# A change to a kernel

A Trainium2 kernel in raw Bass. Each change is traced through the code before it is run; then its result is given, and at the end why.

## The inputs

From the reference program:

~~~python
kernel_name = 'mk_xattn_ffn_d1_seqx_r8_817af8'
~~~

The reference program's inputs, by name, type and shape:

~~~text
x: float32 [8, 256, 128]
ctx_1024: float32 [8, 256, 128]
L0_xattn_Wi_w: float32 [8, 384]
L0_xattn_Wi_b: float32 [8]
L0_xattn_Wf_w: float32 [8, 384]
L0_xattn_Wf_b: float32 [8]
L0_xattn_gn_w: float32 [128]
L0_xattn_gn_b: float32 [128]
L0_ffn_router_w: float32 [128, 8]
L0_ffn_w1: float32 [8, 128, 128]
L0_ffn_w2: float32 [8, 128, 128]
L0_ffn_shared_gate_up: float32 [128, 256]
L0_ffn_shared_down: float32 [128, 128]
L0_ffn_shared_gate_w: float32 [128, 1]
~~~

## The kernel

This version passes the check below. Parts that the changes do not touch are left out, as marked.

~~~python
import numpy as np
from contextlib import ExitStack
import concourse.bass as bass
from concourse import mybir
B, S, D = 8, 256, 128
H, HD = 8, 16
E = 8
P = 128
C = 64
NT = B * S // P
TPB = S // P
NC = S // C
VW = HD + 1
HW = H * VW
BH = B * H
GRP = 4
NG = NT // GRP
HB = B // 2
HR = HB * H
EPS = 1e-5
NEG = -1e30
K_ID, K_BLK, K_TRI, K_IOTA, K_ONE, K_EPS, K_HALF = 0, 128, 136, 200, 208, 209, 210
K_MASK = K_HALF + 16
K_COLS = K_MASK + H * VW
def xattn_moe(nc, x_d, ctx_d, wi_d, wf_d, bi_d, bf_d, gnw_d, gnb_d, router_d, gate_d, w1_d, w2_d, gu_d,
# ... lines 26 to 29 left out
    with ctx:
# ... lines 31 to 35 left out
        sel = sb("sel", [64, E + 1, P], f16)
        xs = sb("xs", [P, NT, D])
# ... lines 38 to 53 left out
        w1 = sb("w1", [P, E + 2, D])
        w12 = sb("w12", [P, 2, E + 2, D], f16)
        w2 = sb("w2", [P, E + 1, D])
        wr = sb("wr", [P, E + 1])
        wr2 = sb("wr2", [P, 2, E + 1], f16)
        st1 = sb("st1", [P, NT, 6])
# ... lines 60 to 69 left out
        mm = sb("mm", [BH, S])
# ... lines 71 to 78 left out
        mb = sb("mb", [P, 2, TPB, H, C])
# ... lines 80 to 88 left out
        sq = sb("sq", [P, TPB * H, HD])
        vs = sb("vs", [P, TPB * H])
        ve = sb("ve", [P, TPB * H])
        rstd = sb("rstd", [P, TPB * H])
# ... lines 93 to 124 left out
        neghalf = const[:, K_HALF:K_HALF + 16]
        bank = [ctx.enter_context(nc.psum_tensor(f"bank{i}", [P, 512], f32)) for i in range(8)]
# ... lines 127 to 131 left out
        consts_in, gatew_in, gn_in, ffn_in = sem("consts_in"), sem("gatew_in"), sem("gn_in"), sem("ffn_in")
        x_in = [sem(f"x_in{g}") for g in range(NG)]
        ctx_in = [sem(f"ctx_in{g}") for g in range(NG)]
        m_out, m_in, q_in, out_done = sem("m_out"), [sem("m_in0"), sem("m_in1")], \
# ... lines 136 to 138 left out
        qT_done, kT_done, qT_hi, kT_hi, qT_lo, kT_lo = (sem(n) for n in (
            "qT_done", "kT_done", "qT_hi", "kT_hi", "qT_lo", "kT_lo"))
        qT_copied = sem("qT_copied")
# ... lines 142 to 145 left out
        m_ready, negR_ready, md_ready, fac_ready = sem("m_ready"), sem("negR_ready"), sem("md_ready"), \
            sem("fac_ready")
        tokT_done, tok_ready = sem("tokT_done"), sem("tok_ready")
        w1_hi, w1_lo = sem("w1_hi"), sem("w1_lo")
        dve_chain, pool_chain = sem("dve_chain"), sem("pool_chain")
        expo0_ready = sem("expo0_ready")
        kw_ready, expo_ready, decay_ready, xg_ready = sem("kw_ready"), sem("expo_ready"), \
            sem("decay_ready"), sem("xg_ready")
        scores_done, ct_ready, ct_hi, ct_lo = sem("scores_done"), sem("ct_ready"), sem("ct_hi"), sem("ct_lo")
        state_done, cst_ready, intra_done, inter_done, y_ready = sem("state_done"), sem("cst_ready"), \
            sem("intra_done"), sem("inter_done"), sem("y_ready")
        vc_ready, back_copied, cT_hi = sem("vc_ready"), sem("back_copied"), sem("cT_hi")
        yw_ready, sq_ready, ve_ready, rstd_ready = sem("yw_ready"), sem("sq_ready"), sem("ve_ready"), \
            sem("rstd_ready")
# ... lines 160 to 174 left out
        def store(sp, b):
            sp.wait_ge(ob_ready, b + 1)
            sp.dma_start(o_v[:, b * TPB:(b + 1) * TPB, :], ob[:, b % 2]).then_inc(out_done[b % 2], 16)
        def normalise(dve, g):
            dve.wait_ge(rstd1_ready, g + 1)
            for t in range(g * GRP, (g + 1) * GRP):
# ... lines 181 to 186 stand in the diff
                tok[:, T_G + t, b, :].rearrange("p (h o) -> p h o", o=1).to_broadcast([P, H, C]), ALU.add)
        def minus_m(eng, k, ts):
            ddf = dd[:, k, ts].rearrange("p t h i -> p (t h i)")
            return eng.tensor_tensor(ddf, ddf, mb[:, k, ts].rearrange("p t h i -> p (t h i)"), ALU.subtract)
        def ct_low(eng, k):
            return eng.tensor_tensor(
                ct2[:, k, 1].rearrange("p t h i -> p (t h i)"), ct[:, k].rearrange("p t h i -> p (t h i)"),
                ct2[:, k, 0].rearrange("p t h i -> p (t h i)"), ALU.subtract)
# ... lines 195 to 197 left out
        def _(sp):
            def tiles(g):
                a = g * GRP
                sp.dma_start(xs[:, a:a + GRP, :], x_v[:, a:a + GRP, :]).then_inc(x_in[g], 16)
                sp.dma_start(cx[:, a:a + GRP, :], c_v[:, a:a + GRP, :]).then_inc(ctx_in[g], 16)
            tiles(0)
            sp.dma_start(const[:, :], const_d).then_inc(consts_in, 16)
            tiles(1)
            sp.dma_start(wg[0:H, :], wi_d).then_inc(gatew_in, 16)
            sp.dma_start(wg[H:2 * H, :], wf_d).then_inc(gatew_in, 16)
            sp.dma_start(bi[:, :], bi_d).then_inc(gatew_in, 16)
            sp.dma_start(bf[:, :], bf_d).then_inc(gatew_in, 16)
            tiles(2)
# ... lines 211 to 223 stand in the diff
                sp.wait_ge(qT_hi, g + 1)
                sp.wait_ge(qT_lo, g + 1)
                if b >= 2:
                    sp.wait_ge(scores_done, TPB * (b - 1))
                for h in range(H):
# ... lines 229 to 260 stand in the diff
            for b in range(B - 2, B):
                store(sp, b)
            for k in range(2):
                sp.wait_ge(out_done[k], 16 * (B // 2))
        @block.gpsimd
        def _(pool):
            G = nc.gpsimd
            G.memset(v2[:, 0, :, :, HD:VW], 1.0).then_inc(ones_set, 1)
            G.memset(v2[:, 1, :, :, HD:VW], 0.0).then_inc(ones_set, 1)
            G.memset(wk[:, :, :], 0.0).then_inc(ones_set, 1)
            G.memset(wq[:, 0:C], 0.0).then_inc(ones_set, 1)
            G.memset(ti[0:C, 0, :, :], 0.0).then_inc(ones_set, 1)
            G.memset(cT2[:, :], 0.0).then_inc(ones_set, 1)
            G.memset(qblk[:, 1].rearrange("p a h s -> p (a h s)").bitcast(f32), 0.0).then_inc(zeros_set, 1)
            pool.wait_ge(consts_in, 16)
            def inverse_root(g):
                pool.wait_ge(var1_ready, g + 1)
                s = slice(g * GRP, (g + 1) * GRP)
                G.tensor_tensor(rs1[:, s], ve1[:, s], neghalf[:, 0:GRP], ALU.pow).then_inc(rstd1_ready, 1)
            def values_low(g):
                pool.wait_ge(v_hi, g + 1)
                a = slice(g * GRP, (g + 1) * GRP)
                G.tensor_tensor(v2[:, 1, a, :, 0:HD], vc[:, a].rearrange("p t (h d) -> p t h d", h=H),
                                v2[:, 0, a, :, 0:HD], ALU.subtract).then_inc(v_lo, 1)
            def masked_g(b):
                if b >= 2:
                    pool.wait_ge(ct_ready, TPB * (b - 1))
                if b == HB:
                    pool.wait_ge(tok_ready, 2)
                for t in range(TPB if b >= 1 else 1):
                    ins = mask_tile(G, b, t)
                ins.then_inc(pool_chain, 1)
            def exponent(b):
                k = b % 2
                pool.wait_ge(pool_chain, b + 1)
                pool.wait_ge(m_in[k], 32 * (b // 2 + 1))
                minus_m(G, k, slice(0, TPB if b >= 1 else 1)).then_inc(expo_ready, 1)
            def weighted_values(b):
                k = b % 2
                pool.wait_ge(vc_ready, b * TPB // GRP + 1)
                if b >= 2:
                    pool.wait_ge(state_done, b - 1)
                for v in range(4):
                    a = b * TPB + (1 if v == 3 else 0)
                    G.tensor_tensor(
                        kw[:, k, v, :, 0:HD], vc[:, a].rearrange("p (h d) -> p h d", h=H),
                        tok[:, T_WK + v, b, :].rearrange("p (h o) -> p h o", o=1).to_broadcast([P, H, HD]),
                        ALU.mult)
                G.tensor_copy(kw[:, k, :, :, HD], tok[:, T_WK:T_WK + 4, b, :]).then_inc(kw_ready, 1)
            def residual_bias(b):
                if b >= 2:
                    pool.wait_ge(x2_ready, b - 1)
                for t in range(TPB):
                    ins = G.tensor_tensor(xg[:, b % 2, t], xs[:, b * TPB + t], gnb[:, :], ALU.add)
                ins.then_inc(xg_ready, 1)
            def times_weight(b):
                pool.wait_ge(y_ready, b + 1)
                if b >= 1:
                    pool.wait_ge(x2_ready, b)
# ... lines 320 to 326 stand in the diff
                pool.wait_ge(back_copied, b + 1)
                G.tensor_tensor(ob[:, b % 2], ob[:, b % 2], x2[:, b % 2], ALU.add).then_inc(ob_ready, 1)
# ... lines 329 to 361 stand in the diff
                finish(b)
        @block.scalar
        def _(act):
            A = nc.scalar
            A.preload_act_table_set("natural_log_exp_and_others")
            def values_high(g):
                act.wait_ge(vc_ready, g + 1)
                a = slice(g * GRP, (g + 1) * GRP)
                A.copy(v2[:, 0, a, :, 0:HD], vc[:, a].rearrange("p t (h d) -> p t h d", h=H)).then_inc(v_hi, 1)
            def ctx_high(g):
                s = slice(g * GRP * P, (g + 1) * GRP * P)
                act.wait_ge(kT_done, g + 1)
                A.copy(kT2[:, 0, s], CBANK[g][:, :]).then_inc(kT_hi, 1)
            def q_high(g):
# ... lines 376 to 381 stand in the diff
                act.wait_ge(gatew_in, 64)
                act.wait_ge(gateT_done, hf + 1)
                A.activation(absf[r, :], bank[6][r, S:2 * S], ACT.Abs, bias=bf[r, :]).then_inc(abs_ready, 1)
                act.wait_ge(abs_ready, hf + 1)
                A.activation(ef[r, :], absf[r, :], ACT.Exp, scale=-1.0).then_inc(act_chain, 1)
                act.wait_ge(act_chain, hf + 1)
                A.activation(lf[r, :], ef[r, :], ACT.Ln, bias=one[r, :]).then_inc(ln_ready, 1)
            def factors(hf):
                r = slice(hf * HR, (hf + 1) * HR)
                act.wait_ge(negR_ready, hf + 1)
                for n in range(NC - 1):
                    A.activation(wk[r, n, 0:(n + 1) * C], gg[r, 0:(n + 1) * C], ACT.Exp,
                                 bias=negR[r, n:n + 1])
                    A.activation(wq[r, (n + 1) * C:(n + 2) * C], mm[r, (n + 1) * C:(n + 2) * C],
                                 ACT.Exp, bias=mm[r, (n + 1) * C - 1:(n + 1) * C], scale=-1.0)
                act.wait_ge(md_ready, hf + 1)
                A.activation(em[r, :], md[r, :], ACT.Exp, scale=-1.0).then_inc(fac_ready, 1)
            def decay(b):
                act.wait_ge(expo_ready, b + 1)
                if b == 0:
                    act.wait_ge(expo0_ready, 1)
                f = dd[:, b % 2].rearrange("p t h i -> p (t h i)")
                A.activation(f, f, ACT.Exp).then_inc(decay_ready, 1)
            def ct_high(b):
                k = b % 2
                act.wait_ge(ct_ready, TPB * (b + 1))
                if b >= 2:
                    act.wait_ge(intra_done, TPB * (b - 1))
                A.copy(ct2[:, k, 0].rearrange("p t h i -> p (t h i)"),
                       ct[:, k].rearrange("p t h i -> p (t h i)")).then_inc(ct_hi, 1)
            def xn_high(b):
                act.wait_ge(xnT_done, b + 1)
                A.copy(xnT2[:, 0], pX[:, 0:S]).then_inc(xnT_hi, 1)
            def router_exp(b):
                act.wait_ge(lm_ready, b + 1)
                A.activation(ex[:, :, :], lm[:, :, :], ACT.Exp).then_inc(ex_ready, 1)
            def silu(b, s):
                n = HSESS * b + s
                act.wait_ge(hid_done, n + 1)
                if n >= 2:
                    act.wait_ge(hc_ready, n - 1)
                w = 2 * S if s < HSESS - 1 else S
                A.activation(hh[:, n % 2].rearrange("p e s -> p (e s)")[:, 0:w], pH[n % 2][:, 0:w],
                             ACT.Silu).then_inc(silu_ready, 1)
            ctx_high(0)
# ... lines 427 to 445 stand in the diff
                A.copy(cT2[0:E + 1, :], pX[0:E + 1, S:2 * S]).then_inc(cT_hi, 1)
            def experts_sum(b):
                act.wait_ge(down_done, HSESS * (b + 1))
                A.copy(yT[:, :], pY[:, 0:S]).then_inc(yT_ready, 1)
            def back_copy(b):
                act.wait_ge(back_done, b + 1)
# ... lines 452 to 488 stand in the diff
            experts_sum(B - 1)
            back_copy(B - 1)
        @block.tensor
        def _(pe):
            PAIR = ((0, 0), (1, 0), (0, 1))
            pe.wait_ge(consts_in, 16)
            def turn_ctx(g):
                pe.wait_ge(ctx_in[g], 16)
                for t in range(GRP):
                    ins = pe.transpose(CBANK[g][:, t * P:(t + 1) * P], cx[:, g * GRP + t], ident)
                ins.then_inc(kT_done, 1)
            def turn_q(g):
                pe.wait_ge(q_ready, g + 1)
                for t in range(GRP):
                    ins = pe.transpose(QBANK[g][:, t * P:(t + 1) * P], q[:, g * GRP + t, :], ident)
                ins.then_inc(qT_done, 1)
            def gates(g):
                pe.wait_ge(qT_lo, g + 1)
                pe.wait_ge(kT_lo, g + 1)
                for t in range(g * GRP, (g + 1) * GRP):
                    o = bank[4][:, t * 16:(t + 1) * 16]
                    s = slice(t * P, (t + 1) * P)
                    for j, src in enumerate((qT2, kT2)):
                        for i, (u, v) in enumerate(PAIR):
                            ins = pe.matmul(o, src[:, u, s], wg2[:, v, j],
                                            start=(i + j == 0), stop=(i == 2 and j == 1))
                return ins
            def turn_gates(hf):
                n = hf + 1
                pe.wait_ge(gtok_ready, n)
                for i in range(2):
                    for t in range(TPB):
                        ins = pe.transpose(bank[6][0:n * HR, (i * TPB + t) * P:(i * TPB + t + 1) * P],
                                           gtok[:, i, t, 0:n * HB].rearrange("p b h -> p (b h)"), ident)
                ins.then_inc(gateT_done, 1)
            def turn_factors(hf):
                r = slice(hf * HR, (hf + 1) * HR)
                pe.wait_ge(fac_ready, hf + 1)
                pe.wait_ge(md_ready, hf + 1)
                if hf:
                    pe.wait_ge(tok_ready, hf)
                parts = [gg[r, 0:P], gg[r, P:S], em[r, 0:P], em[r, P:S], wq[r, 0:P], wq[r, P:S],
                         wk[r, 0, 0:P], wk[r, 1, 0:P], wk[r, 2, 0:P], wk[r, 2, P:S]]
                for i, part in enumerate(parts):
                    ins = pe.transpose(bank[7][:, i * HR:(i + 1) * HR], part, ident[r, r])
                ins.then_inc(tokT_done, 1)
# ... lines 535 to 540 stand in the diff
                    for half in range(2):
                        n = 2 * t + half
                        a = b * S + n * C
                        ins = pe.matmul(pS[t][half * C:(half + 1) * C, :], kT2[:, u, a:a + C],
                                        qblk[:, k, v, :, n * C:(n + 1) * C],
                                        start=(i == 0), stop=(i == 2))
                ins.then_inc(scores_done, 1)
            def states(b):
                k = b % 2
                pe.wait_ge(kw_ready, b + 1)
                if b >= 1:
                    pe.wait_ge(y_ready, b)
                pe.matmul(pC[:, 0:3 * HW], cx[:, b * TPB], kw[:, k, 0:3].rearrange("p n h v -> p (n h v)"),
                          start=True, stop=False)
                pe.matmul(pC[:, 2 * HW:3 * HW], cx[:, b * TPB + 1], kw[:, k, 3].rearrange("p h v -> p (h v)"),
                          start=False, stop=True).then_inc(state_done, 1)
            def intra(b, t, hs):
                k = b % 2
                if t == 0 and hs[0] == 0:
                    pe.wait_ge(ct_lo, b + 1)
                    pe.wait_ge(v_lo, b * TPB // GRP + 1)
                    if b >= 1:
                        pe.wait_ge(y_ready, b)
# ... lines 564 to 573 left out
            def inter(b):
                k = b % 2
                pe.wait_ge(cst_ready, b + 1)
                for n in range(1, NC):
                    t, half = n // 2, n % 2
# ... lines 579 to 582 left out
            def xn_turn(b):
                pe.wait_ge(xn_ready, b + 1)
                pe.wait_ge(ct_ready, TPB * min(b + 2, B))
                for t in range(TPB):
                    ins = pe.transpose(pX[:, t * P:(t + 1) * P], xn[:, t], ident)
                ins.then_inc(xnT_done, 1)
            def logits(b):
                pe.wait_ge(xnT_lo, b + 1)
                for t in range(TPB):
                    s = slice(t * P, (t + 1) * P)
                    for i, (u, v) in enumerate(PAIR):
                        ins = pe.matmul(pX[:, S + t * (E + 1):S + (t + 1) * (E + 1)], xnT2[:, u, s], wr2[:, v],
                                        start=(i == 0), stop=(i == 2))
                ins.then_inc(logits_done, 1)
            def comb_turn(b):
                pe.wait_ge(comb_ready, b + 1)
                for t in range(TPB):
                    ins = pe.transpose(pX[0:E + 1, S + t * P:S + (t + 1) * P], comb[:, t], ident)
                ins.then_inc(combT_done, 1)
            def hidden(b, s):
# ... lines 603 to 612 left out
            def weights(b, s):
# ... lines 614 to 622 left out
            def down(b, s):
# ... lines 624 to 627 left out
                for j in range(2 if s < HSESS - 1 else 1):
                    e = 2 * s + j
                    ins = pe.matmul(pY[:, 0:S], w2[:, e], hc[:, n % 2, j], start=(e == 0), stop=(e == E))
# ... lines 631 to 648 left out
            gates(0)
            gates(1).then_inc(gates_done, 1)
            turn_gates(0)
            turn_q(2)
            scores(0, 0)
# ... lines 654 to 719 stand in the diff
            V = nc.vector
            chain = [0]
            def step(ins):
                chain[0] += 1
                ins.then_inc(dve_chain, 1)
                return chain[0]
            def settle(n=None):
                dve.wait_ge(dve_chain, chain[0] if n is None else n)
            def link(ins):
                step(ins)
                settle()
            def over(ap, n):
                m = ap.shape[1]
                return ap.rearrange("p (m o) -> p m o", o=1).to_broadcast([ap.shape[0], m, n])
# ... lines 734 to 751 stand in the diff
                dve.wait_ge(gates_done, hf + 1)
                src = bank[4][:, 0:2 * H * NT].rearrange("p (b t g h) -> p b t g h", b=B, t=TPB, g=2)
                bs = slice(hf * HB, (hf + 1) * HB)
                for i in range(2):
                    for t in range(TPB):
                        ins = V.tensor_copy(gtok[:, i, t, bs], src[:, bs, t, i, :])
                ins.then_inc(gtok_ready, 1)
            def gate_rows(hf):
                r = slice(hf * HR, (hf + 1) * HR)
                gi, gf = bank[6][r, 0:S], bank[6][r, S:2 * S]
                dve.wait_ge(abs_ready, hf + 1)
                dve.wait_ge(gatew_in, 64)
                link(V.tensor_scalar(mf[r, :], gf, bf[r, :], 0.0, ALU.add, ALU.min))
                dve.wait_ge(ln_ready, hf + 1)
                link(V.tensor_tensor_scan(csum[r, :], mf[r, :], lf[r, :], 0.0, ALU.add, ALU.subtract))
                link(V.scalar_tensor_tensor(gg[r, :], gi, bi[r, :], csum[r, :], ALU.add, ALU.subtract))
                V.tensor_tensor_scan(mm[r, :], gg[r, :], gg[r, :], -3e38, ALU.max, ALU.max)\
                    .then_inc(m_ready, 1)
                dve.wait_ge(m_ready, hf + 1)
                V.tensor_scalar(negR[r, :], mm[r, C - 1::C], -1.0, None, ALU.mult).then_inc(negR_ready, 1)
                V.tensor_tensor(md[r, :], csum[r, :], mm[r, :], ALU.add).then_inc(md_ready, 1)
            def token_factors(hf):
                dve.wait_ge(tokT_done, hf + 1)
                V.tensor_copy(tok[:, :, hf * HB:(hf + 1) * HB].rearrange("p i b h -> p i (b h)"),
                              bank[7][:, 0:10 * HR].rearrange("p (i r) -> p i r", i=10)).then_inc(tok_ready, 1)
                dve.wait_ge(tok_ready, hf + 1)
            def centre(g):
                dve.wait_ge(ctx_in[g], 16)
                hs, a = slice(g * GRP * H, (g + 1) * GRP * H), slice(g * GRP, (g + 1) * GRP)
                x = cx[:, a].rearrange("p t (h d) -> p (t h) d", h=H)
                link(V.tensor_reduce(vsum[:, hs], x, AX.X, ALU.add))
# ... lines 783 to 818 stand in the diff
                dve.wait_ge(scores_done, TPB * b + t + 1)
                V.scalar_tensor_tensor(ct[:, k, t].rearrange("p h i -> p (h i)"), pS[t][:, :],
                                       HD ** -0.5, dd[:, k, t].rearrange("p h i -> p (h i)"),
                                       ALU.mult, ALU.mult).then_inc(ct_ready, 1)
            def states(b):
                dve.wait_ge(state_done, b + 1)
                if b >= 2:
                    dve.wait_ge(inter_done, b - 1)
                V.tensor_tensor(cst[:, b % 2].rearrange("p n h v -> p n (h v)"),
                                pC[:, 0:3 * HW].rearrange("p (n m) -> p n m", n=3),
                                mask.rearrange("p (o m) -> p o m", o=1).to_broadcast([P, 3, HW]),
                                ALU.mult).then_inc(cst_ready, 1)
            def sums(b):
                dve.wait_ge(inter_done, b + 1)
                step(V.tensor_tensor(ti[C:P, 0], pC[C:P, 0:HW].rearrange("p (h v) -> p h v", h=H),
                                     over(tok[C:P, T_WQ, b, :], VW), ALU.mult))
                link(V.tensor_tensor(ti[:, 1], pC[:, HW:2 * HW].rearrange("p (h v) -> p h v", h=H),
                                     over(tok[:, T_WQ + 1, b, :], VW), ALU.mult))
                dve.wait_ge(intra_done, TPB * (b + 1))
                V.tensor_tensor(y[:, :].rearrange("p t h v -> p (t h v)"), pP[:, 0:2 * HW],
                                ti[:, :].rearrange("p t h v -> p (t h v)"), ALU.add).then_inc(y_ready, 1)
            def variance(b):
                dve.wait_ge(sq_ready, b + 1)
                link(V.tensor_reduce(vs[:, :], sq[:, :, :], AX.X, ALU.add))
                V.scalar_tensor_tensor(ve[:, :], vs[:, :], 1.0 / HD, den2[:, :, :].rearrange("p t h -> p (t h)"),
                                       ALU.mult, ALU.add).then_inc(ve_ready, 1)
            def group_norm(b):
                k = b % 2
                dve.wait_ge(rstd_ready, b + 1)
# ... lines 848 to 863 left out
            def layer_norm(b):
                dve.wait_ge(rs2_ready, b + 1)
                if b >= 1:
                    dve.wait_ge(xnT_done, b)
                for t in range(TPB):
                    ins = V.tensor_scalar(xn[:, t], x2[:, b % 2, t], mv2[:, t, 0:1], rs2[:, t:t + 1],
                                          ALU.subtract, ALU.mult)
                ins.then_inc(xn_ready, 1)
            def xn_low(b):
                dve.wait_ge(xnT_hi, b + 1)
                V.tensor_tensor(xnT2[:, 1], pX[:, 0:S], xnT2[:, 0], ALU.subtract).then_inc(xnT_lo, 1)
            def den_low(b):
                dve.wait_ge(y_ready, b + 1)
                return step(V.scalar_tensor_tensor(den[:, :, :], y[:, :, :, HD], -1.0,
                                                   tok[:, T_EM:T_EM + TPB, b, :], ALU.mult, ALU.max))
            def den_high(n):
                settle(n)
                return step(V.tensor_tensor(den[:, :, :], y[:, :, :, HD], den[:, :, :], ALU.max))
            def den_guard(n):
                settle(n)
                return step(V.tensor_scalar(den[:, :, :], den[:, :, :], 1e-6, None, ALU.add))
            def den_square(n):
                settle(n)
                return step(V.scalar_tensor_tensor(den2[:, :, :], den[:, :, :], EPS, den[:, :, :],
                                                   ALU.mult, ALU.mult))
            def route(f, b):
# ... lines 890 to 925 left out
            def cT_low(b):
                dve.wait_ge(cT_hi, b + 1)
                V.tensor_tensor(cT2[32:32 + E + 1, :], pX[0:E + 1, S:2 * S], cT2[0:E + 1, :], ALU.subtract)\
                    .then_inc(cT_ready, 1)
            def weigh(b, s):
# ... lines 931 to 939 left out
                else:
                    link(V.tensor_tensor(up[:, :], pH[n % 2][:, S:2 * S], hh[:, n % 2, 0], ALU.mult))
                    V.tensor_tensor(hc[:, n % 2, 0], pB[:, 0:S], up[:, :], ALU.mult).then_inc(hc_ready, 1)
            def low_half(b):
                dve.wait_ge(ct_hi, b + 1)
                if b >= 2:
                    dve.wait_ge(intra_done, TPB * (b - 1))
                ct_low(V, b % 2).then_inc(ct_lo, 1)
            for t in range(TPB):
# ... lines 949 to 995 stand in the diff
    c[:, K_ID:K_ID + P] = np.eye(P)
    c[p, K_BLK + p // HD] = 1
    c[:, K_TRI:K_TRI + C] = np.where(np.arange(C)[None, :] < (p % C)[:, None], NEG, 0)
    c[:, K_IOTA:K_IOTA + E] = np.arange(E)
    c[:, K_ONE] = 1
    c[:, K_EPS] = EPS
    c[:, K_HALF:K_HALF + 16] = -0.5
    for h in range(H):
        c[h * HD:(h + 1) * HD, K_MASK + h * VW:K_MASK + (h + 1) * VW] = HD ** -0.5
    sel = np.zeros((64, E + 1, P), np.float16)
    for e in range(E + 1):
        sel[e, e] = 1
        sel[32 + e, e] = 1
    return c, sel
def kernel(**inputs):
# ... lines 1011 to 1016 left out
    const, sel = constants()
# ... lines 1018 to 1029 left out
    args.append(nc.dram_tensor("m_scratch", (NC, BH, C), _mybir.dt.float32, kind="Internal").ap())
# ... lines 1031 to 1034 left out
~~~

## The check

Each version is built for the chip and then run in the instruction-level simulator with its race detector on. The run must end, and the outputs must be finite and agree with the reference within bounds. A version can fail by a data race, a semaphore race, a deadlock, NaN or inf, wrong values, a read of memory that it has not written, or a refusal by the build. The simulator fills memory that was never written with NaN and refuses most reads of bytes that still belong to an earlier tile.

## Change 1, to the kernel above

~~~diff
--- before.py
+++ after.py
@@ -181,6 +181,19 @@
                 ins = nc.vector.tensor_scalar(q[:, t], xs[:, t], mv1[:, t, 0:1], rs1[:, t:t + 1],
                                               ALU.subtract, ALU.mult)
             ins.then_inc(q_ready, 1)
+        def m_copy(eng, hf):
+            r = slice(hf * HR, (hf + 1) * HR)
+            eng.wait_ge(m_ready, hf + 1)
+            eng.dma_start(m_scratch[:, r, :].rearrange("n r i -> r n i"),
+                          mm[r, :].rearrange("r (n i) -> r n i", n=NC)).then_inc(m_out, 16)
+        def m_rows(eng, b):
+            if b >= 2:
+                eng.wait_ge(decay_ready, b - 1)
+            for half in range(2):
+                src = m_scratch[half::2, b * H:(b + 1) * H, :].rearrange("(o t) h i -> o t (h i)", o=1)\
+                    .to_broadcast([C, TPB, H * C])
+                eng.dma_start(mb[half * C:(half + 1) * C, b % 2].rearrange("p t h i -> p t (h i)"),
+                              src).then_inc(m_in[b % 2], 16)
         def mask_tile(eng, b, t):
             return eng.tensor_tensor(
                 dd[:, b % 2, t], tri.rearrange("p (o i) -> p o i", o=1).to_broadcast([P, H, C]),
@@ -211,13 +224,6 @@
             tiles(3)
             sp.dma_start(gnw[:, :], gnw_d).then_inc(gn_in, 16)
             sp.dma_start(gnb[:, :], gnb_d).then_inc(gn_in, 16)
-            sp.dma_start(w1[:, 0:E, :], w1_d.rearrange("e d f -> d e f")).then_inc(ffn_in, 16)
-            sp.dma_start(w1[:, E:E + 2, :], gu_d.rearrange("d (g f) -> d g f", g=2)).then_inc(ffn_in, 16)
-            sp.dma_start(w2[:, 0:E, :], w2_d.rearrange("e f d -> f e d")).then_inc(ffn_in, 16)
-            sp.dma_start(w2[:, E, :], down_d).then_inc(ffn_in, 16)
-            sp.dma_start(wr[:, 0:E], router_d).then_inc(ffn_in, 16)
-            sp.dma_start(wr[:, E:E + 1], gate_d).then_inc(ffn_in, 16)
-            sp.dma_start(sel[:, :, :], sel_d).then_inc(ffn_in, 16)
             def q_planes(b):
                 g = b * TPB // GRP
                 sp.wait_ge(zeros_set, 2)
@@ -229,32 +235,22 @@
                     r = slice(h * HD, (h + 1) * HD)
                     sp.dma_start(qblk[r, b % 2, :, h, :], qT2[r, :, b * S:(b + 1) * S])\
                         .then_inc(q_in[b % 2], 16)
-            def m_rows(b):
-                if b >= 2:
-                    sp.wait_ge(decay_ready, b - 1)
-                for half in range(2):
-                    src = m_scratch[half::2, b * H:(b + 1) * H, :].rearrange("(o t) h i -> o t (h i)", o=1)\
-                        .to_broadcast([C, TPB, H * C])
-                    sp.dma_start(mb[half * C:(half + 1) * C, b % 2].rearrange("p t h i -> p t (h i)"),
-                                 src).then_inc(m_in[b % 2], 16)
-            def m_copy(hf):
-                r = slice(hf * HR, (hf + 1) * HR)
-                sp.wait_ge(m_ready, hf + 1)
-                sp.dma_start(m_scratch[:, r, :].rearrange("n r i -> r n i"),
-                             mm[r, :].rearrange("r (n i) -> r n i", n=NC)).then_inc(m_out, 16)
             q_planes(0)
-            m_copy(0)
-            sp.wait_ge(m_out, 16)
-            m_rows(0)
-            m_rows(1)
             q_planes(1)
+            sp.dma_start(w1[:, 0:E, :], w1_d.rearrange("e d f -> d e f")).then_inc(ffn_in, 16)
+            sp.dma_start(w1[:, E:E + 2, :], gu_d.rearrange("d (g f) -> d g f", g=2)).then_inc(ffn_in, 16)
+            sp.dma_start(w2[:, 0:E, :], w2_d.rearrange("e f d -> f e d")).then_inc(ffn_in, 16)
+            sp.dma_start(w2[:, E, :], down_d).then_inc(ffn_in, 16)
+            sp.dma_start(wr[:, 0:E], router_d).then_inc(ffn_in, 16)
+            sp.dma_start(wr[:, E:E + 1], gate_d).then_inc(ffn_in, 16)
+            sp.dma_start(sel[:, :, :], sel_d).then_inc(ffn_in, 16)
             for b in range(B):
                 if b == 1:
-                    m_copy(1)
+                    m_copy(sp, 1)
                 if b + 2 < B:
                     if b + 2 == HB:
                         sp.wait_ge(m_out, 32)
-                    m_rows(b + 2)
+                    m_rows(sp, b + 2)
                     q_planes(b + 2)
                 if b >= 2:
                     store(sp, b - 2)
@@ -320,7 +316,10 @@
                 G.tensor_tensor(yw[:, :, :].rearrange("p t (h d) -> p t h d", h=H), y[:, :, :, 0:HD],
                                 gnw[:, :].rearrange("p (o h d) -> p o h d", o=1, h=H)
                                 .to_broadcast([P, TPB, H, HD]), ALU.mult).then_inc(yw_ready, 1)
-            def inverse_root2(b):
+            def head_root(b):
+                pool.wait_ge(ve_ready, b + 1)
+                G.tensor_tensor(rstd[:, :], ve[:, :], neghalf, ALU.pow).then_inc(rstd_ready, 1)
+            def token_root(b):
                 pool.wait_ge(ve2_ready, b + 1)
                 G.tensor_tensor(rs2[:, :], ve2[:, :], neghalf[:, 0:TPB], ALU.pow).then_inc(rs2_ready, 1)
             def finish(b):
@@ -329,33 +328,40 @@
             inverse_root(0)
             inverse_root(1)
             inverse_root(2)
+            pool.wait_ge(gn_in, 32)
+            residual_bias(0)
             inverse_root(3)
             pool.wait_ge(tok_ready, 1)
             masked_g(0)
             exponent(0)
             weighted_values(0)
+            values_low(0)
             masked_g(1)
-            values_low(0)
             exponent(1)
             weighted_values(1)
-            pool.wait_ge(gn_in, 32)
-            residual_bias(0)
+            times_weight(0)
+            head_root(0)
+            residual_bias(1)
             pool.wait_ge(w1_hi, 1)
             G.tensor_tensor(w12[:, 1], w1[:, :, :], w12[:, 0], ALU.subtract).then_inc(w1_lo, 1)
-            for b in range(B):
+            token_root(0)
+            masked_g(2)
+            exponent(2)
+            values_low(1)
+            weighted_values(2)
+            for b in range(1, B):
                 if b + 2 < B:
                     masked_g(b + 2)
                     exponent(b + 2)
                 times_weight(b)
                 if b + 1 < B:
                     residual_bias(b + 1)
-                pool.wait_ge(ve_ready, b + 1)
-                G.tensor_tensor(rstd[:, :], ve[:, :], neghalf, ALU.pow).then_inc(rstd_ready, 1)
+                head_root(b)
                 if b >= 2:
                     finish(b - 2)
                 if b + 2 < B:
                     weighted_values(b + 2)
-                inverse_root2(b)
+                token_root(b)
                 if b % 2 == 0 and b // 2 + 1 < NG:
                     values_low(b // 2 + 1)
             for b in range(B - 2, B):
@@ -376,6 +382,8 @@
                 s = slice(g * GRP * P, (g + 1) * GRP * P)
                 act.wait_ge(qT_done, g + 1)
                 A.copy(qT2[:, 0, s], QBANK[g][:, :]).then_inc(qT_hi, 1)
+            def q_copy(g):
+                s = slice(g * GRP * P, (g + 1) * GRP * P)
                 A.copy(qT[:, s], QBANK[g][:, :]).then_inc(qT_copied, 1)
             def softplus(hf):
                 r = slice(hf * HR, (hf + 1) * HR)
@@ -427,19 +435,24 @@
             q_high(0)
             ctx_high(1)
             q_high(1)
+            q_copy(0)
+            q_copy(1)
             ctx_high(2)
             softplus(0)
+            m_copy(act, 0)
+            factors(0)
+            act.wait_ge(m_out, 16)
+            m_rows(act, 0)
+            m_rows(act, 1)
             q_high(2)
-            factors(0)
-            act.wait_ge(ffn_in, 16 * 7)
-            A.copy(w12[:, 0], w1[:, :, :]).then_inc(w1_hi, 1)
+            q_copy(2)
             ctx_high(3)
-            q_high(3)
             decay(0)
             act.wait_ge(ones_set, 6)
             values_high(0)
             ct_high(0)
-            softplus(1)
+            q_high(3)
+            q_copy(3)
             decay(1)
             def cT_high(b):
                 act.wait_ge(combT_done, b + 1)
@@ -452,37 +465,41 @@
                 if b >= 2:
                     act.wait_ge(out_done[b % 2], 16 * (b // 2))
                 A.copy(ob[:, b % 2].rearrange("p t d -> p (t d)"), pY[:, 0:S]).then_inc(back_copied, 1)
-            for b in range(B + 1):
+            def square(b):
+                act.wait_ge(y_ready, b + 1)
+                A.activation(sq[:, :, :], y[:, :, :, 0:HD].rearrange("p t h d -> p (t h) d"), ACT.Square)\
+                    .then_inc(sq_ready, 1)
+            square(0)
+            ct_high(1)
+            act.wait_ge(ffn_in, 16 * 7)
+            A.copy(w12[:, 0], w1[:, :, :]).then_inc(w1_hi, 1)
+            values_high(1)
+            softplus(1)
+            xn_high(0)
+            factors(1)
+            decay(2)
+            for b in range(1, B + 1):
                 f = b - 1
                 if f >= 1:
                     experts_sum(f - 1)
                 if b < B:
-                    act.wait_ge(y_ready, b + 1)
-                    A.activation(sq[:, :, :], y[:, :, :, 0:HD].rearrange("p t h d -> p (t h) d"), ACT.Square)\
-                        .then_inc(sq_ready, 1)
-                if b == 0:
-                    factors(1)
+                    square(b)
+                router_exp(f)
+                A.preload_act_table_set("silu_and_others")
                 if f >= 1:
                     back_copy(f - 1)
-                if f >= 0:
-                    router_exp(f)
-                    A.preload_act_table_set("silu_and_others")
-                if f >= 0:
-                    silu(f, 0)
-                    cT_high(f)
-                    silu(f, 1)
+                silu(f, 0)
+                cT_high(f)
+                silu(f, 1)
                 if b + 1 < B:
                     ct_high(b + 1)
-                if f >= 0:
-                    silu(f, 2)
+                silu(f, 2)
                 if b % 2 == 0 and b // 2 + 1 < NG:
                     values_high(b // 2 + 1)
-                if f >= 0:
-                    silu(f, 3)
-                    silu(f, 4)
-                if 1 <= b < B:
+                silu(f, 3)
+                silu(f, 4)
+                if b < B:
                     A.preload_act_table_set("natural_log_exp_and_others")
-                if b < B:
                     xn_high(b)
                 if b + 2 < B:
                     decay(b + 2)
@@ -535,6 +552,9 @@
             def scores(b, t):
                 k = b % 2
                 pe.wait_ge(q_in[k], 16 * H * (b // 2 + 1))
+                if b == 0:
+                    pe.wait_ge(qT_copied, t + 1)
+                    pe.wait_ge(qT_lo, t + 1)
                 if b >= 1:
                     pe.wait_ge(ct_ready, TPB * (b - 1) + t + 1)
                 for i, (u, v) in enumerate(PAIR):
@@ -654,66 +674,68 @@
             scores(0, 1)
             turn_factors(0)
             turn_ctx(3)
+            pe.wait_ge(qT_lo, 3)
+            pe.wait_ge(qT_copied, 3)
+            states(0)
+            scores(1, 0)
+            scores(1, 1)
+            inter(0)
+            intra(0, 0, range(H))
+            intra(0, 1, range(H))
             turn_q(3)
-            pe.wait_ge(qT_lo, 3)
-            states(0)
+            states(1)
             gates(2)
             gates(3).then_inc(gates_done, 1)
             turn_gates(1)
-            inter(0)
-            intra(0, 0, range(H))
-            intra(0, 1, range(H))
-            for b in range(B + 1):
+            inter(1)
+            intra(1, 0, range(H))
+            intra(1, 1, range(H))
+            xn_turn(0)
+            turn_factors(1)
+            logits(0)
+            pe.wait_ge(w1_lo, 1)
+            pe.wait_ge(qT_copied, NG)
+            for b in range(1, B + 1):
                 f = b - 1
                 ahead = b + 1 < B
-                if b == 0:
-                    turn_factors(1)
-                if b == 1:
-                    pe.wait_ge(w1_lo, 1)
-                    pe.wait_ge(tok_ready, 2)
-                if f >= 0:
-                    hidden(f, 0)
-                    hidden(f, 1)
+                hidden(f, 0)
+                hidden(f, 1)
                 if f >= 1:
                     back(f - 1)
                 if ahead:
                     scores(b + 1, 0)
-                if f >= 0:
-                    comb_turn(f)
+                comb_turn(f)
                 if ahead:
                     states(b + 1)
-                if f >= 0:
-                    hidden(f, 2)
-                    weights(f, 0)
+                hidden(f, 2)
+                if b == 1:
+                    pe.wait_ge(tok_ready, 2)
+                weights(f, 0)
                 if ahead:
                     scores(b + 1, 1)
-                if f >= 0:
-                    weights(f, 1)
-                    down(f, 0)
-                    hidden(f, 3)
-                    weights(f, 2)
-                    down(f, 1)
-                    hidden(f, 4)
+                weights(f, 1)
+                down(f, 0)
+                hidden(f, 3)
+                weights(f, 2)
+                down(f, 1)
+                hidden(f, 4)
                 if ahead:
                     inter(b + 1)
-                if f >= 0:
-                    weights(f, 3)
-                    down(f, 2)
+                weights(f, 3)
+                down(f, 2)
                 if ahead:
                     intra(b + 1, 0, LOW)
                 if b < B:
                     xn_turn(b)
                 if ahead:
                     intra(b + 1, 0, HIGH)
-                if f >= 0:
-                    weights(f, 4)
-                    down(f, 3)
+                weights(f, 4)
+                down(f, 3)
                 if ahead:
                     intra(b + 1, 1, range(H))
                 if b < B:
                     logits(b)
-                if f >= 0:
-                    down(f, 4)
+                down(f, 4)
             back(B - 1)
         @block.vector
         def _(dve):
@@ -734,18 +756,22 @@
             def stats(g):
                 dve.wait_ge(x_in[g], 16)
                 for t in range(g * GRP, (g + 1) * GRP):
-                    step(V.bn_stats(st1[:, t], xs[:, t]))
-                settle()
+                    ins = step(V.bn_stats(st1[:, t], xs[:, t]))
+                return ins
+            def moments(g, n):
+                settle(n)
                 for t in range(g * GRP, (g + 1) * GRP):
                     step(V.bn_aggr(mv1[:, t], st1[:, t]))
                 settle()
                 s = slice(g * GRP, (g + 1) * GRP)
                 V.tensor_scalar(ve1[:, s], mv1[:, s, 1], EPS, None, ALU.add).then_inc(var1_ready, 1)
-            def low(g):
+            def ctx_low(g):
                 s = slice(g * GRP * P, (g + 1) * GRP * P)
                 dve.wait_ge(kT_hi, g + 1)
                 V.tensor_tensor(kT2[:, 1, s], CBANK[g][:, :], kT2[:, 0, s], ALU.subtract).then_inc(kT_lo, 1)
-                dve.wait_ge(qT_copied, g + 1)
+            def q_low(g):
+                s = slice(g * GRP * P, (g + 1) * GRP * P)
+                dve.wait_ge(qT_hi, g + 1)
                 V.tensor_tensor(qT2[:, 1, s], QBANK[g][:, :], qT2[:, 0, s], ALU.subtract)\
                     .then_inc(qT_lo, 1)
             def gate_tokens(hf):
@@ -783,36 +809,36 @@
                 V.scalar_tensor_tensor(vc[:, a].rearrange("p t (h d) -> p (t h) d", h=H), over(vsum[:, hs], HD),
                                        -1.0 / HD, x, ALU.mult, ALU.add).then_inc(vc_ready, 1)
             V.memset(qblk[:, 0].rearrange("p a h s -> p (a h s)").bitcast(f32), 0.0).then_inc(zeros_set, 1)
-            stats(0)
-            stats(1)
+            moments(0, stats(0))
+            moments(1, stats(1))
             normalise(dve, 0)
             normalise(dve, 1)
-            low(0)
+            ctx_low(0)
+            q_low(0)
             dve.wait_ge(wgT_done, 1)
             link(V.tensor_copy(wgT[:, :, :].rearrange("p i g -> p (i g)"), bank[5][:, 0:48]))
             step(V.tensor_copy(wgs[:, 0], wgT[:, 0]))
             link(V.tensor_tensor(wgs[:, 1], wgT[:, 1], wgT[:, 2], ALU.add))
             link(V.tensor_copy(wg2[:, 0], wgs[:, :, :]))
             V.tensor_tensor(wg2[:, 1], wgs[:, :, :], wg2[:, 0], ALU.subtract).then_inc(wg_split, 1)
-            low(1)
-            stats(2)
+            ctx_low(1)
+            q_low(1)
+            n = stats(2)
             gate_tokens(0)
+            moments(2, n)
+            ctx_low(2)
+            gate_rows(0)
+            centre(0)
             normalise(dve, 2)
-            gate_rows(0)
-            low(2)
-            stats(3)
-            normalise(dve, 3)
+            n = stats(3)
             token_factors(0)
-            link(mask_tile(V, 0, 1))
+            step(mask_tile(V, 0, 1))
+            moments(3, n)
+            q_low(2)
+            settle()
             dve.wait_ge(m_in[0], 32)
             minus_m(V, 0, slice(1, 2)).then_inc(expo0_ready, 1)
-            centre(0)
-            low(3)
-            centre(1)
-            gate_tokens(1)
-            dve.wait_ge(ffn_in, 16 * 7)
-            link(V.tensor_copy(wr2[:, 0], wr[:, :]))
-            link(V.tensor_tensor(wr2[:, 1], wr[:, :], wr2[:, 0], ALU.subtract))
+            normalise(dve, 3)
             def scores_decay(b, t):
                 k = b % 2
                 dve.wait_ge(decay_ready, b + 1)
@@ -949,47 +975,55 @@
                 scores_decay(0, t)
             low_half(0)
             states(0)
+            ctx_low(3)
+            centre(1)
+            sums(0)
+            den_square(den_guard(den_high(den_low(0))))
+            variance(0)
+            for t in range(TPB):
+                scores_decay(1, t)
+            q_low(3)
+            states(1)
+            low_half(1)
+            gate_tokens(1)
+            group_norm(0)
             gate_rows(1)
-            for b in range(B + 1):
+            layer_norm(0)
+            dve.wait_ge(ffn_in, 16 * 7)
+            link(V.tensor_copy(wr2[:, 0], wr[:, :]))
+            link(V.tensor_tensor(wr2[:, 1], wr[:, :], wr2[:, 0], ALU.subtract))
+            xn_low(0)
+            for b in range(1, B + 1):
                 f = b - 1
                 ahead = b + 1 < B
                 if b < B:
                     sums(b)
-                if f >= 0:
-                    route(f, b)
-                else:
-                    den_square(den_guard(den_high(den_low(b))))
+                route(f, b)
                 if b < B:
                     variance(b)
-                if f >= 0:
-                    cT_low(f)
-                if b == 0:
+                cT_low(f)
+                if b == 1:
                     token_factors(1)
                 if ahead:
                     scores_decay(b + 1, 0)
-                if f >= 0:
-                    weigh(f, 0)
+                weigh(f, 0)
                 if ahead:
                     scores_decay(b + 1, 1)
                     states(b + 1)
-                if f >= 0:
-                    weigh(f, 1)
+                weigh(f, 1)
                 if b < B:
                     group_norm(b)
-                if f >= 0:
-                    weigh(f, 2)
+                weigh(f, 2)
                 if ahead:
                     low_half(b + 1)
                 if b < B:
                     layer_norm(b)
-                if f >= 0:
-                    weigh(f, 3)
+                weigh(f, 3)
                 if b % 2 == 1 and b // 2 + 2 < NG:
                     centre(b // 2 + 2)
                 if b < B:
                     xn_low(b)
-                if f >= 0:
-                    weigh(f, 4)
+                weigh(f, 4)
 def constants():
     c = np.zeros((P, K_COLS), np.float32)
     p = np.arange(P)
~~~

### Trace

1. Hunks in order.
- `m_copy` and `m_rows` become shared helpers with an engine argument: m_scratch, mm, mb, `m_out`, `m_in`.
- SP: the seven `ffn_in` loads move behind `q_planes(1)`; m_copy(0), m_rows(0) and m_rows(1) leave SP.
- Pool: `head_root` and `token_root` are split out; batch 0 is peeled; `residual_bias(0)` and `values_low(0)` move earlier, `values_low(1)` ahead of the loop.
- ACT: `q_copy` is split from `q_high`; m_copy(0) and m_rows(0), (1) are issued there; batch 0 is peeled; `router_exp` goes ahead of `back_copy`.
- PE: scores(0,t) wait `qT_copied` and `qT_lo`; batch 1 attention moves ahead of the loop; turn_q(3), gates(2) and gates(3) move later; the `tok_ready` 2 wait moves to weights(0,0).
- DVE: `stats` is split from `moments`, `low` into `ctx_low` and `q_low`; `q_low` waits `qT_hi` instead of `qT_copied`; batch 0 is peeled.

2. Does moving the m DMAs to ACT break `m_out`? ACT issues m_copy(0) after `m_ready` 1, then `act.wait_ge(m_out, 16)`. The other +16 is m_copy(sp, 1), behind `m_ready` 2. That needs gate_rows(1), which waits `abs_ready` 2 from softplus(1), later on ACT than the wait. So 16 can only mean the first copy. The DMA page of the Trainium skill says only the full 16 means landed, and ACT waits for it before reading m_scratch. SP's wait for 32 covers rows of batches 4 to 7. Closed.

3. `m_in`: m_rows(0) gives m_in[0] 32, m_rows(1) gives m_in[1] 32. SP's m_rows(2) waits `decay_ready` 1; decay(0) waits both `expo_ready` 1 and `expo0_ready` 1, which follow the pool and DVE waits on m_in[0] 32. The second 32 cannot meet the first waits, and mb[:,0] has been read. m_rows(3) waits `decay_ready` 2 in the same way. SP's read of m_scratch for batch 2 is behind ACT's wait through that chain. Closed.

4. Does SP stall the weights? q_planes(0) and q_planes(1) need `qT_hi` 1, `qT_lo` 1 and `zeros_set` 2, none of which needs `ffn_in`. The 7 x 16 = 112 matches `16 * 7` on ACT and DVE. wr2 is written before xn_low(0), so logits(0), behind `xnT_lo` 1, finds it. Closed.

5. Early DVE. `n = stats(2)` returns the last chain number, since `ins = step(...)` holds an integer; `settle(n)` waits for exactly those bn_stats. For group 3, mask_tile is stepped after n, and `settle()` before `minus_m` uses the newer total. ctx_low(2) needs `kT_hi` 3, which ACT issues before softplus(0). q_low(2) needs q_high(2), after factors(0), `m_out` 16 and m_rows; gate_rows(0) supplies those and stands earlier on DVE. No cycle.

6. First batch by hand. PE: scores(0,0) needs `qT_copied` 1 and `qT_lo` 1; turn_factors(0) needs `fac_ready` 1; states(0) needs `qT_lo` 3, `qT_copied` 3 and `kw_ready` 1. scores(1,t) needs ct_ready 1, 2, so decay(0). intra(0) needs `ct_lo` 1 and `v_lo` 1; ACT runs decay(0), values_high(0), ct_high(0) before q_high(3), and pool runs values_low(0) before masked_g(1). So turn_q(3) is reached, `qT_done` 4 releases ACT's q_high(3), and decay(1) follows with `expo_ready` 2.

7. Second batch. sums(0) gives `y_ready` 1; square(0), variance(0) and head_root(0) follow. scores_decay(1) needs `decay_ready` 2. states(1) on PE needs `kw_ready` 2 and `y_ready` 1. ct_high(1) needs ct_ready 4, low_half(1) needs ct_hi 2. gates(3) needs `qT_lo` 4 and `kT_lo` 4, both earlier on DVE than gate_tokens(1). softplus(1) needs `gateT_done` 2; gate_rows(1) follows it. token_root(0) follows pool's w1_lo, which needs `w1_hi`, ahead of softplus(1) on ACT. layer_norm(0), xn_turn(0), xn_high(0), then factors(1) and turn_factors(1): all in compatible order. No deadlock.

8. Is y overwritten early? sums(1) stands behind group_norm(0), which waits `rstd_ready` 1; head_root(0) follows times_weight(0) on pool, and variance(0) waited `sq_ready` 1. All readers are past.

9. Loop, b=1: masked_g(3) waits ct_ready 4, met before the loop; decay(2) waits `expo_ready` 3, given before pool's loop. b=2 runs values_high(2), with centre(2) done at b=1; intra(2) wants `v_lo` 2, from the peeled values_low(1). b=8: router_exp(7) needs route(7,8), which waits nothing from back_copy(6) in the printed lines. Activation sets: Ln and Exp stay ahead of the first silu preload; later turns switch back before decay. Closed.

10. bank[7]: turn_factors(1) writes it, token_factors(1) reads it at b=1 after cT_low(0). PE now waits `tok_ready` 2 only before weights(0,0). hidden(0,0..2), scores(2,0), comb_turn(0) and states(2) run earlier. The definitions of pH, pB and the others are left out; the placement is consistent with pB being bank[7].

11. CBANK[3]: ctx_low(3) now follows low_half(0) on DVE, so intra(0) may write pP before it. Likewise turn_q(3) now waits only `q_ready` 4 after intra(0,1). These matter if CBANK[3] or QBANK[3] is pP's bank; that mapping is left out. The wait `qT_copied, NG` just before hidden suggests QBANK[3] lies in a hidden bank.

12. q_low(g) and q_copy(g) both read QBANK[g] with no order between them: DVE waits `qT_hi`, and ACT issues q_copy after q_high. For g=2, q_copy(2) directly follows q_high(2). Outputs are distinct (qT2 plane 1 and qT). The PSUM page of the Trainium skill says two engines on one bank and quadrant collide on silicon, reads against reads included. That is a real hardware hazard. As memory accesses, two reads change no data, and whether the check's detector counts them is not shown.

13. Are later overwrites of QBANK covered now that `qT_lo` no longer implies `qT_copied`? scores(0,0) and (0,1) wait counts 1 and 2, states(0) 3, hidden NG. xn_turn(0) also stands behind ct_ready 4, hence decay(1), which follows q_copy(3) on ACT. If inter reads qT, batches 0 to 7 find groups 0 to 3 copied by these waits. Closed.

14. Weighing: no cycle, no ambiguous count and no unwritten read appears. The riskiest access is q_copy beside q_low on one bank; overwrites after it are closed by the added PE waits, but the read-read overlap stays as a possible conflict. The unseen bank map is the second doubt. The forecast is a pass, with a bank conflict or race as the main alternative.

Verdict before the run: it passes the check (chance of passing: 60 in 100).

### Result

The version failed with a data race.

~~~text
PsumBankConflict: PSUM bank conflict (core 0): Activation READ(bank0) and the earlier DVE READ(bank0) both use PSUM bank 0, partitions 0-31, and nothing orders them: the earlier instruction is DVE instruction #29 and engine Activation is only synchronized with DVE instructions through #27.
Prior Instruction I-2653 : DVE TensorTensor wait:S[qT_hi]>=1 out=[dt.float16@qT2_set+2048:[[4096, 128], [1, 512]]] in=[dt.float32@bank0_set:[[512, 128], [1, 512]], dt.float16@qT2_set:[[4096, 128], [1, 512]]] op=AluOpType.subtract  update:S[qT_lo]++1
Current Instruction I-441 : ACT TensorCopy out=[dt.float32@qT_set:[[2048, 128], [1, 512]]] in=[dt.float32@bank0_set:[[512, 128], [1, 512]]]  update:S[qT_copied]++1
~~~

## Trying a fix

Step 12: Activation's `q_copy(0)` is unordered with DVE instruction #29, `q_low(0)`, on bank 0. Every group needs `q_copy(g)` to wait `qT_lo` g + 1. Group 3 would then deadlock through `decay(1)`, so `q_low(3)` must precede `variance(0)` and `scores_decay(1, t)`.

~~~diff
--- before.py
+++ after.py
@@ -384,4 +384,5 @@
                 A.copy(qT2[:, 0, s], QBANK[g][:, :]).then_inc(qT_hi, 1)
             def q_copy(g):
+                act.wait_ge(qT_lo, g + 1)
                 s = slice(g * GRP * P, (g + 1) * GRP * P)
                 A.copy(qT[:, s], QBANK[g][:, :]).then_inc(qT_copied, 1)
@@ -980,8 +981,8 @@
             sums(0)
             den_square(den_guard(den_high(den_low(0))))
+            q_low(3)
             variance(0)
             for t in range(TPB):
                 scores_decay(1, t)
-            q_low(3)
             states(1)
             low_half(1)
~~~

Each copy now follows the subtraction on its bank. `q_low(2)` needs nothing behind `q_copy(2)`; the moved `q_low(3)` needs only `q_high(3)`, ahead of `decay(1)` and `square(0)`. The left-out PE start must reach `wgT_done` without `kT_hi` 3. A second bank conflict could still show, chiefly CBANK[3] or QBANK[3] against pP, which `ctx_low(3)` and `turn_q(3)` may now meet. A pass is somewhat more likely than not. Chance of passing: 69 in 100.

The patched version passed the check.

The run confirms the two edits together; the patched version was not run on a chip. It cures the fault. "Every group needs `q_copy(g)` to wait `qT_lo` g + 1" is too strong: any order of the two reads serves, and group 3 already had one. In the failing version `decay(1)` followed `q_copy(3)` on ACT, and `q_low(3)` stood behind `scores_decay(1, t)`, which waits for `decay_ready` 2. The wait was needed for groups 0 to 2 only; leaving it out for group 3 would have made the move of `q_low(3)` unnecessary. So "must precede" is too strong as well: even with the wait, `q_copy(3)` could instead have followed `square(0)`. Given up is the possible overlap of `q_copy` with `q_low` in groups 0 to 2. PE's `qT_lo` waits beside those on `qT_copied` are now redundant.

## Why change 1 failed

Two engines may not access one PSUM bank and quadrant at the same time, reads against reads included. The rule comes from the message, and the PSUM page states it too.

Before the change, ACT ran both copies out of `QBANK[g]`, the second with `.then_inc(qT_copied, 1)`, and DVE waited `qT_copied` at g + 1, so DVE's read followed both ACT reads.

A chip would be exposed too: the page measured ScalarE-read with VectorE-read raising `PSUM_COLLISION` and returning wrong data when the accesses overlap in time.

The trace in hindsight. Step 12 found the fault and then discounted it: "As memory accesses, two reads change no data, and whether the check's detector counts them is not shown." The PSUM page, which the step itself cites, includes reads against reads. The removed `dve.wait_ge(qT_copied, g + 1)` showed the old order. Step 14 then ranked a hazard with no ordering below a pass.

Step 12 gave g = 2 as its example; at g = 0 and g = 1 the pair is unordered as well, and g = 0 is the one reported. Its "with no order between them" is false for g = 3, where `decay_ready` 2 puts `q_low(3)` after `q_copy(3)`.

Step 7 holds for the failing version. Its order, with `q_low(3)` behind `scores_decay(1, t)`, is what a `qT_lo` wait in `q_copy(3)` would have turned into a cycle; the patched version moves `q_low(3)` ahead.

To carry over. When a wait is moved to an earlier increment so that a second engine may read a PSUM bank sooner, check every other access to that bank by the first engine: any two accesses to one bank and quadrant from different engines need an order, two reads included. The order may already come through another semaphore, as it did for group 3.
